# A change to a kernel

A Trainium2 kernel in raw Bass. Each change is traced through the code before it is run; then its result is given, and at the end why.

## The inputs

The reference program's inputs, by name, type and shape:

~~~text
x: float32 [6250, 256]
src: int32 [100000]
dst: int32 [100000]
L0_gnn_weight: float32 [256, 256]
L0_gnn_attn_l: float32 [4, 64]
L0_gnn_attn_r: float32 [4, 64]
L0_ffn_router_w: float32 [8, 256]
L0_ffn_w1: float32 [8, 256, 256]
L0_ffn_b1: float32 [8, 256]
L0_ffn_w2: float32 [8, 256, 256]
L0_ffn_b2: float32 [8, 256]
~~~

## The kernel

This version passes the check below. Parts that the changes do not touch are left out, as marked.

~~~python
import itertools
import concourse.bass as bass
from concourse import mybir
from contextlib import ExitStack
N, D, H, C, E = 6250, 256, 4, 64, 8
P = 128
KT = D // P
TILES = -(-N // P)
GT = 7
GROUPS = TILES // GT
LAST = N - (P - 1) * TILES
TAIL = N - (TILES - 1) * P
EPS = 1e-5
SLOPE = 0.01
SPLIT = 64.0
UNSPLIT = 1.0 / (SPLIT * SPLIT)
H_SPLIT = 8.0
H_UNSPLIT = 1.0 / (H_SPLIT * SPLIT)
# ... lines 19 to 22 left out
RING = 2 * GT
# ... lines 24 to 26 left out
EXT = D + 2 * H
EARLY = 3
XT_RING = 3
PACE = 5
HEAD_PIECES = 2
VARS = 2 * GT + GT
XPAIRS = -(-GT // 2)
assert HEAD_PIECES + 2 * GROUPS == PIECES
EDGES = 100000
assert P * TILES <= EDGES
assert TILES == GROUPS * GT and 0 < LAST < TILES and TAIL <= P
# ... lines 38 to 51 left out
NP = len(PAIRS)
# ... lines 53 to 60 left out
X2_RING = 4
SCATTER_LAG = 7
PACK = 4
WORDS = -(-TILES // PACK)
EXTRA_WORDS = -(-EXTRAS // PACK)
# ... lines 66 to 71 stand in the diff
    ALU = mybir.AluOpType
    ACT = mybir.ActivationFunctionType
    X = mybir.AxisListType.X
    ENG = mybir.EngineType
    table = nc.dram_tensor("token_table", (P * TILES, ROW), fp32, kind="Internal").ap()
    ctx = ExitStack()
    with ctx:
        def sb(name, shape, dt=fp32):
            return ctx.enter_context(nc.sbuf_tensor(name, shape, dt))
        def sem(name):
            return ctx.enter_context(nc.semaphore(name))
        def sems(name, n):
            return [sem(f"{name}{i}") for i in range(n)]
        bank = [ctx.enter_context(nc.psum_tensor(f"bank{i}", [P, 512], fp32)) for i in range(8)]
        ident = sb("ident", [P, P])
        before = sb("before", [P, P])
        before16 = sb("before16", [P, P], fp16)
        ones16 = sb("ones16", [P, P], fp16)
# ... lines 90 to 104 left out
        eights = sb("eights", [P, P], fp16)
# ... lines 106 to 120 left out
        b2_in = sb("b2_in", [64, E, D])
        b2_hi = sb("b2_hi", [64, E, D], fp16)
        b2_parts = sb("b2_parts", [P, E, D], fp16)
        w_hi = [sb(f"w{n}_hi", [P, E, KT, D], fp16) for n in (1, 2)]
        w_lo = [sb(f"w{n}_lo", [P, E, KT, D], fp16) for n in (1, 2)]
# ... lines 126 to 141 left out
        hot = work[:, 0:n_hot].bitcast(fp16).rearrange("p (t n) -> p t n", t=TILES)
        at = n_hot
        tile_val = work[:, at:at + n_val].bitcast(fp16).rearrange("p (t n q) -> p t n q", t=TILES, n=2)
        at += n_val
        tile_hot = work[:, at:at + n_val // 2 + 1].bitcast(fp16)[:, 0:n_val].rearrange("p (t q) -> p t q", t=TILES)
        at += n_val // 2 + 1
        picked = work[:, at:at + TILES * NP].rearrange("p (t n) -> p t n", t=TILES)
# ... lines 149 to 152 left out
        x2T = work[:, at:at + X2_RING * D].bitcast(fp16).rearrange("p (r h d) -> p r h d", r=X2_RING, h=2)
# ... lines 154 to 179 left out
        gap = sb("gap", [P, GT])
        gap_exp = sb("gap_exp", [P, GT])
        gap_sum = sb("gap_sum", [P, GT])
        share = sb("share", [P, 2, GT])
# ... lines 184 to 191 stand in the diff
        totals = sb("totals", [NP, P])
        start_row = sb("start_row", [P, NP])
        start_col = sb("start_col", [NP, 1])
        place = sb("place", [P, TILES])
# ... lines 196 to 213 left out
        h_hi = sb("h_hi", [P, RINGS, D], fp16)
        h_lo = sb("h_lo", [P, RINGS, D], fp16)
        s_const = sem("constants_made")
# ... lines 217 to 220 left out
        s_small = sem("small_inputs_loaded")
# ... lines 222 to 232 left out
        s_b2_hi = sem("second_biases_hi")
# ... lines 234 to 240 left out
        s_xT = sem("edge_tile_in_sbuf")
        s_proj = sem("edge_tile_projected")
        s_xta = sem("projection_in_sbuf")
# ... lines 244 to 249 left out
        s_logit = sem("logits_done")
        s_scaled = sem("logits_scaled")
        s_gap = sem("logit_gap")
        s_gapexp = sem("logit_gap_exp")
# ... lines 254 to 260 stand in the diff
        v_r = sem("vector_route_chain")
        v_s = sem("vector_stats_chain")
        s_total = sem("totals_done")
        s_totals_sb = sem("totals_in_sbuf")
        s_start = sem("starts_done")
# ... lines 266 to 304 left out
            def ready(self):
                at_least(self.eng, self.s, self.n)
            def __call__(self, ins):
                self.n += 1
                return ins.then_inc(self.s, 1)
        def x_rows(ap, g):
            return ap[0:(P - 1) * TILES, :].rearrange("(p t) d -> p t d", t=TILES)[:, g * GT:(g + 1) * GT, :]
# ... lines 312 to 317 stand in the diff
            return range(HEAD_PIECES + 2 * g, HEAD_PIECES + 2 * g + 2)
        def piece(n):
            return n % 2, n // 2
        def load_edges(eng, n, edge):
# ... lines 322 to 337 left out
        def _(sp):
# ... lines 339 to 359 left out
            for n in pieces_of(0):
# ... lines 361 to 365 left out
            for g in range(GROUPS):
                if g + 1 < GROUPS:
# ... lines 368 to 370 left out
                if g + 1 < GROUPS:
                    for n in pieces_of(g + 1):
                        load_piece(n)
            store(GROUPS - 1)
# ... lines 375 to 377 left out
        def _(pool):
            nc.gpsimd.memset(ident[:], 1.0).then_inc(s_const, 1)
            nc.gpsimd.memset(before[:], 1.0).then_inc(s_const, 1)
            nc.gpsimd.memset(spare[:], 1.0).then_inc(s_const, 1)
            nc.gpsimd.memset(b2_parts[:], 0.0).then_inc(s_const, 1)
            nc.gpsimd.memset(eights[:], 0.0).then_inc(s_const, 1)
            nc.gpsimd.memset(ones16[:], 1.0).then_inc(s_const, 1)
            pool.wait_ge(s_const, 1)
            nc.gpsimd.affine_select(out=ident[:], in_=ident[:], compare_op=ALU.is_equal, fill=0.0, base=0,
                                    pattern=[[-1, P]], channel_multiplier=1).then_inc(s_const, 1)
# ... lines 388 to 397 left out
            for t in range(GT):
                gather(t)
                if t == 0:
                    pool.wait_ge(s_const, 2)
                    nc.gpsimd.affine_select(out=before[:], in_=before[:], compare_op=ALU.is_gt, fill=0.0, base=0,
                                            pattern=[[1, P]], channel_multiplier=-1).then_inc(s_const, 1)
                if t == 1:
                    nc.gpsimd.iota(token[:], pattern=[[1, TILES]], base=0, channel_multiplier=TILES,
                                   allow_small_or_imprecise_dtypes=True).then_inc(s_const, 1)
            for t in range(GT, GT + EARLY):
                gather(t)
            for g in range(GROUPS):
                for t in range((g + 1) * GT + EARLY, min((g + 2) * GT + EARLY, TILES)):
                    gather(t)
                if g == 0:
                    nc.gpsimd.iota(iota[:], pattern=[[1, P]], base=0, channel_multiplier=0,
                                   allow_small_or_imprecise_dtypes=True).then_inc(s_const, 1)
                    nc.gpsimd.iota(iota_p[:], pattern=[[1, 1]], base=0, channel_multiplier=1,
                                   allow_small_or_imprecise_dtypes=True).then_inc(s_const, 1)
                    nc.gpsimd.iota(iota_tile[:], pattern=[[P, TILES]], base=0, channel_multiplier=0,
                                   allow_small_or_imprecise_dtypes=True).then_inc(s_const, 1)
# ... lines 419 to 435 left out
            pool.wait_ge(s_store[0], 16 * ((GROUPS + 1) // 2))
            pool.wait_ge(s_store[1], 16 * (GROUPS // 2))
# ... lines 438 to 445 left out
        def _(act):
# ... lines 447 to 450 left out
            act.dma_start(router_in[:], router_w).then_inc(s_small, 16)
            act.dma_start(b1_in[:], b1.rearrange("e (h f) -> (e h) f", h=KT)).then_inc(s_small, 16)
            for part in (0, 32):
                act.dma_start(b2_in[part:part + 1, :, :], b2.rearrange("(o e) d -> o e d", o=1)).then_inc(s_small, 16)
            def piece_hi(n):
                which, e = piece(n)
                act.wait_ge(s_stage[n % STAGE], 16 * (n // STAGE + 1))
                nc.scalar.activation(w_hi[which][:, e, :, :].rearrange("p k n -> p (k n)"), stage[:, n % STAGE, :],
                                     ACT.Copy, scale=SPLIT).then_inc(s_piece_hi, 1)
            def edge_to_sbuf(t):
                act.wait_ge(s_tr, t + 1)
                nc.scalar.copy(xT[:, t % XT_RING, :, :, :].rearrange("p n k c -> p (n k c)"), bank[t % 2][:]).then_inc(s_xT, 1)
            def projection_to_sbuf(t):
# ... lines 464 to 467 left out
                nc.scalar.copy(xta[:, g % 2, t % GT, :], bank[2 + t % 2][:, 0:EXT]).then_inc(s_xta, 1)
            def edge_exp(g):
                act.wait_ge(s_shift, g + 1)
                nc.scalar.activation(expo[:], shifted[:], ACT.Exp).then_inc(s_exp, 1)
# ... lines 472 to 475 left out
                nc.scalar.copy(x1T[:, begin:end, :, :].rearrange("p t k c -> p (t k c)"),
                               bank[4 + (g * XPAIRS + n) % 2][:, 0:(end - begin) * D]).then_inc(s_x1sb, 1)
            def roots(g):
                act.wait_ge(s_var, g + 1)
# ... lines 480 to 485 stand in the diff
            ring_end = RING * 2 * D
            x_end = ring_end + 2 * GT * D
            def clear(begin, end):
                nc.scalar.activation(flat_acc[:, begin:end].rearrange("p (n c) -> p n c", c=P),
                                     ident[:].unsqueeze(1).to_broadcast([P, (end - begin) // P, P]), ACT.Copy, scale=0.0).then_inc(s_zero, 1)
            act.wait_ge(s_mid, 1)
            for k in range(KT):
                last = nc.scalar.copy(w_ext[:, k, 0:D], bank[4 + k][:, 0:D])
            last.then_inc(s_mid_sb, 1)
            for n in range(HEAD_PIECES):
                piece_hi(n)
            act.wait_ge(s_const, 3)
# ... lines 498 to 503 left out
                    projection_to_sbuf(t - 1)
            projection_to_sbuf(GT - 1)
            for g in range(GROUPS):
                more = g + 1 < GROUPS
# ... lines 508 to 550 stand in the diff
            for g in range(GROUPS):
                act.wait_ge(s_tiled, g + 1)
                nc.scalar.activation(tile_val[:, g * GT:(g + 1) * GT, 0, :], tile_hot[:, g * GT:(g + 1) * GT, :], ACT.Copy,
                                     scale=iota_p[:, 0:1]).then_inc(s_val_p, 1)
                if g in ON_ACT:
                    for t in range(g * GT, (g + 1) * GT):
                        last = nc.scalar.activation(tile_val[:, t, 1, :], tile_hot[:, t, :], ACT.Copy, scale=float(t))
                    last.then_inc(s_val_act, 1)
            act.wait_ge(s_order, 1)
            nc.scalar.copy(order_t[:], bank[1][0:2 * TILES, 0:P]).then_inc(s_order_t, 1)
            def sorted_normal(k):
                act.wait_ge(s_rows[k % ROWS_RING], 16 * (k // ROWS_RING + 1))
                row = rows[:, k % ROWS_RING, :]
                nc.scalar.activation(x2[:, k % X2_RING, :], row[:, 0:D], ACT.Identity,
                                     bias=row[:, SHIFT:SHIFT + 1], scale=row[:, RSTD:RSTD + 1]).then_inc(s_x2, 1)
            def sorted_hi(k):
                act.wait_ge(s_back, k + 1)
                nc.scalar.activation(x2T[:, k % X2_RING, 0, :], bank[6 + k % 2][:, 0:D], ACT.Copy, scale=SPLIT).then_inc(s_sx_hi, 1)
            def hidden(i, bias_of):
# ... lines 570 to 572 left out
                for f in range(KT):
                    last = nc.scalar.activation(h32[:, i % RINGS, f * P:(f + 1) * P], bank[i % RINGS][:, f * P:(f + 1) * P], ACT.Gelu,
                                                bias=bias_of(f), scale=UNSPLIT)
                last.then_inc(s_gelu, 1)
            def hidden_hi(i):
                act.wait_ge(s_gelu, i + 1)
                nc.scalar.activation(h_hi[:, i % RINGS, :], h32[:, i % RINGS, :], ACT.Copy, scale=H_SPLIT).then_inc(s_hhi, 1)
            experts = {}
            def load_experts():
                _, words = nc.values_load_multi_w_load_instructions(
# ... lines 583 to 611 left out
        def _(dve):
            setup = Chain(dve, v_setup)
            nc.vector.memset(centre_off[:], -1.0 / D)
            dve.wait_ge(s_const, 7)
            nc.vector.tensor_scalar(centre[:], ident[:], -1.0 / D, None, ALU.add).then_inc(s_centre, 1)
# ... lines 617 to 625 left out
                nc.vector.memset(steps_uv[0:1, n:n + 1], float(PAIRS[n][0] - a + E * (PAIRS[n][1] - b)))
            for n in range(PACK):
                nc.vector.memset(six_bits[:, :, n], float(64 ** n))
            nc.vector.memset(expert_parts[:], 0.0)
            nc.vector.memset(extra_parts[:], 0.0)
# ... lines 631 to 638 stand in the diff
            dve.sem_inc(s_memsets, 1)
            def piece_lo(n):
                which, e = piece(n)
                dve.wait_ge(s_piece_hi, n + 1)
                nc.vector.scalar_tensor_tensor(out=w_lo[which][:, e, :, :].rearrange("p k n -> p (k n)"), in0=stage[:, n % STAGE, :],
                                               scalar=SPLIT, in1=w_hi[which][:, e, :, :].rearrange("p k n -> p (k n)"),
                                               op0=ALU.mult, op1=ALU.subtract).then_inc(s_piece_lo, 1)
            edge, route, stat = Chain(dve, v_e), Chain(dve, v_r), Chain(dve, v_s)
            wide = [P, GT, E]
            powers = power2[:].unsqueeze(1).to_broadcast(wide)
            def attention_columns():
                dve.wait_ge(s_attn, 32)
                dve.wait_ge(s_mid_sb, 1)
                for n, to in enumerate((w_ext[:, :, D:D + H], w_left[:])):
                    setup.ready()
                    setup(nc.vector.tensor_tensor(attn_prod[:], w_ext[:, :, 0:D].rearrange("p k (h c) -> p k h c", h=H),
                                                  attn[:, n, :, :].unsqueeze(1).to_broadcast([P, KT, H, C]), ALU.mult))
                    setup.ready()
                    setup(nc.vector.tensor_reduce(to, attn_prod[:], X, ALU.add))
                setup.ready()
# ... lines 659 to 667 left out
            def second_biases():
                dve.wait_ge(s_b2_hi, 1)
                setup(nc.vector.scalar_tensor_tensor(out=b2_parts[32:33, :, :].rearrange("p e d -> p (e d)"),
                                                     in0=b2_in[32:33, :, :].rearrange("p e d -> p (e d)"), scalar=SPLIT,
                                                     in1=b2_hi[32:33, :, :].rearrange("p e d -> p (e d)"),
                                                     op0=ALU.mult, op1=ALU.subtract))
            def early_constants():
                dve.wait_ge(s_const, 9)
                setup(nc.vector.tensor_scalar(valid[:], token[:], float(N), None, ALU.is_lt))
                setup(nc.vector.tensor_copy(before16[:], before[:]))
                setup.ready()
                setup(nc.vector.tensor_scalar(shift_out[:], valid[:], 8192.0, -8192.0, ALU.mult, ALU.add))
                dve.sem_inc(s_memsets, 1)
            def pick_constants():
                dve.wait_ge(s_const, 12)
                both = slice(0, 2 * TILES)
                setup(nc.vector.tensor_scalar(part_of[:], iota_p[both, :], float(TILES), None, ALU.is_ge))
                setup.ready()
                setup(nc.vector.scalar_tensor_tensor(out=tile_row[:], in0=part_of[:], scalar=-float(TILES), in1=iota_p[both, :],
                                                     op0=ALU.mult, op1=ALU.add))
                setup(nc.vector.tensor_scalar(tile_step[:], part_of[:], 1.0 - TILES, float(TILES), ALU.mult, ALU.add))
                setup.ready()
                setup(nc.vector.tensor_scalar(pick[:, 0:TILES], iota[both, 0:TILES], tile_row[:, 0:1], tile_step[:, 0:1],
                                              ALU.is_equal, ALU.mult))
            def edge_stats(t):
                dve.wait_ge(s_gather[t % RING], 32 * (t // RING + 1))
                nc.vector.bn_stats(stats[:, t % GT, :], xds[:, t % RING, 0, :])
                nc.vector.bn_stats(stats[:, GT + t % GT, :], xds[:, t % RING, 1, :]).then_inc(s_stat, 1)
            def variances(first, last, tiles):
# ... lines 697 to 708 left out
                nc.vector.tensor_tensor(var[:, these], spread[:, these], apart[:, these], ALU.add).then_inc(s_var, 1)
            def step(g):
                now, past, more = g < GROUPS, g > 0, g + 1 < GROUPS
                b, q = g % 2, 1 - g % 2
                first, last = 0 if now else 2 * GT, VARS
                nxt = (g + 1) * GT
                mine = pair_hot[:, (g - 1) * GT:g * GT, :]
                dve.wait_ge(s_root, g + 1)
                edge(nc.vector.reciprocal(base[:, first:last], root[:, first:last]))
                edge.ready()
                edge(nc.vector.scalar_tensor_tensor(out=newton[:, first:last], in0=base[:, first:last], scalar=-0.5,
                                                    in1=base[:, first:last], op0=ALU.mult, op1=ALU.mult))
                if more:
                    edge_stats(nxt)
                edge.ready()
                edge(nc.vector.tensor_tensor(newton[:, first:last], newton[:, first:last], var[:, first:last], ALU.mult))
                if past:
                    dve.wait_ge(s_logit, g)
                edge.ready()
                edge(nc.vector.scalar_tensor_tensor(out=rstd[:, first:last], in0=newton[:, first:last], scalar=1.5,
                                                    in1=base[:, first:last], op0=ALU.add, op1=ALU.mult))
                if now:
                    dve.wait_ge(s_xta, nxt)
                edge.ready()
                if now:
                    edge(nc.vector.tensor_tensor(scaled[:], xta[:, b, :, D:EXT].rearrange("p t (n h) -> p t n h", n=2),
                                                 rstd[:, 0:2 * GT].rearrange("p (n t) -> p t n", n=2).unsqueeze(3).to_broadcast([P, GT, 2, H]),
                                                 ALU.mult))
                if past:
                    nc.vector.tensor_tensor(logit[:], logit_bank(g - 1), rstd[:, 2 * GT:VARS].unsqueeze(2).to_broadcast(wide),
                                            ALU.mult).then_inc(s_scaled, 1)
                    nc.vector.tensor_copy(row_out[:, q, :, RSTD], rstd[:, 2 * GT:VARS])
                if now:
                    edge.ready()
                    edge(nc.vector.tensor_tensor(score[:], scaled[:, :, 0, :], scaled[:, :, 1, :], ALU.add))
                if past:
                    dve.wait_ge(s_scaled, g)
                    route(nc.vector.tensor_reduce(best[:, 0, :], logit[:], X, ALU.max))
                    nc.vector.scalar_tensor_tensor(out=row_out[:, q, :, SHIFT], in0=mean2[:], scalar=-0.5,
                                                   in1=rstd[:, 2 * GT:VARS], op0=ALU.mult, op1=ALU.mult)
                if now:
# ... lines 750 to 752 left out
                if past:
                    route.ready()
                    route(nc.vector.tensor_tensor(hit[:], logit[:], best[:, 0, :].unsqueeze(2).to_broadcast(wide), ALU.is_equal))
                if now:
                    edge.ready()
                    edge(nc.vector.tensor_reduce(top[:], lrelu[:], X, ALU.max))
                if past:
                    route.ready()
                    route(nc.vector.tensor_tensor(hit[:], hit[:], powers, ALU.mult))
                if now:
                    edge.ready()
                    nc.vector.tensor_tensor(shifted[:], lrelu[:], top[:].unsqueeze(2).to_broadcast([P, GT, H]),
                                            ALU.subtract).then_inc(s_shift, 1)
                if past:
                    route.ready()
# ... lines 768 to 775 stand in the diff
                                                         in0=chosen[:, 0, :, :].rearrange("p t e -> p (t e)"), scalar=LOW,
                                                         in1=logit[:].rearrange("p t e -> p (t e)"), op0=ALU.mult, op1=ALU.add))
                if now:
                    dve.wait_ge(s_exp, g + 1)
                    edge(nc.vector.tensor_reduce(total[:], expo[:], X, ALU.add))
                if past:
                    route.ready()
                    route(nc.vector.tensor_reduce(best[:, 1, :], rest[:], X, ALU.max))
                if now:
                    edge.ready()
                    edge(nc.vector.reciprocal(total[:], total[:]))
                if past:
                    route.ready()
                    nc.vector.tensor_tensor(gap[:], best[:, 1, :], best[:, 0, :], ALU.subtract).then_inc(s_gap, 1)
                    route(nc.vector.tensor_tensor(hit[:], rest[:], best[:, 1, :].unsqueeze(2).to_broadcast(wide), ALU.is_equal))
                if now:
                    edge.ready()
                    edge(nc.vector.tensor_tensor(total[:], total[:], rstd[:, 0:GT], ALU.mult))
                if past:
                    route.ready()
                    route(nc.vector.tensor_tensor(hit[:], hit[:], powers, ALU.mult))
                if now:
                    edge.ready()
                    edge(nc.vector.tensor_tensor(alpha[:], expo[:], total[:].unsqueeze(2).to_broadcast([P, GT, H]), ALU.mult))
                if past:
                    route.ready()
                    route(nc.vector.tensor_reduce(key[:, 1, :], hit[:], X, ALU.max))
                if now:
# ... lines 804 to 809 stand in the diff
                    nc.vector.tensor_tensor(chosen[:, 1, :, :], powers, key[:, 1, :].unsqueeze(2).to_broadcast(wide), ALU.is_equal)
                    if g * GT > LAST:
                        route.ready()
                        route(nc.vector.tensor_tensor(code[:], code[:], valid[:, (g - 1) * GT:g * GT], ALU.mult))
                    route.ready()
                    nc.vector.tensor_tensor(mine, pair_code[:].unsqueeze(1).to_broadcast([P, GT, NP]),
                                            code[:].unsqueeze(2).to_broadcast([P, GT, NP]), ALU.is_equal).then_inc(s_hot, 1)
# ... lines 817 to 831 stand in the diff
                    edge.ready()
                    nc.vector.tensor_tensor(row_out[:, b, :, 0:D].rearrange("p t (h c) -> p t h c", h=H),
                                            xres[:, b, :, :].rearrange("p t (h c) -> p t h c", h=H),
                                            message[:].unsqueeze(2).to_broadcast([P, GT, H, C]), ALU.add).then_inc(s_x1, 1)
                if more:
                    for t in range(2, 5):
                        edge_stats(nxt + t)
                if now:
# ... lines 840 to 843 left out
                if more:
                    edge_stats(nxt + 5)
                if more:
                    edge_stats(nxt + 6)
                if now:
# ... lines 849 to 855 stand in the diff
                    dve.wait_ge(s_rank, g)
                    nc.vector.tensor_tensor(ranked[:], rank_bank, mine, ALU.mult).then_inc(s_ranked, 1)
                    route.ready()
                    route(nc.vector.reciprocal(gap_sum[:], gap_sum[:]))
                    dve.wait_ge(s_ranked, g)
                    nc.vector.tensor_reduce(rank[:, (g - 1) * GT:g * GT], ranked[:], X, ALU.add)
                    route.ready()
                    nc.vector.tensor_scalar(share[:, 0, :], gap_sum[:], H_UNSPLIT, None, ALU.mult)
                    route(nc.vector.scalar_tensor_tensor(out=share[:, 1, :], in0=gap_exp[:], scalar=H_UNSPLIT, in1=gap_sum[:],
                                                         op0=ALU.mult, op1=ALU.mult))
                    route.ready()
                    for n in range(2):
                        ins = nc.vector.tensor_tensor(weighted[:, n, :, :], chosen[:, n, :, :],
                                                      share[:, n, :].unsqueeze(2).to_broadcast(wide), ALU.mult)
                    route(ins)
                    route.ready()
                    nc.vector.tensor_tensor(row_out[:, q, :, COMB:COMB + E], weighted[:, 0, :, :], weighted[:, 1, :, :],
                                            ALU.add).then_inc(s_comb, 1)
            attention_columns()
            edge_stats(0)
            for n in range(HEAD_PIECES):
                piece_lo(n)
            edge_stats(1)
            small_inputs()
            for t in range(2, GT):
                edge_stats(t)
                if t == 3:
                    router_columns()
            variances(0, 2 * GT, GT)
            early_constants()
            for g in range(GROUPS + 1):
# ... lines 887 to 905 stand in the diff
            order_chain(nc.vector.tensor_reduce(place[:], picked[:], X, ALU.add))
            cuts.ready()
            cuts(nc.vector.tensor_scalar(cut_tile[:], cut_tile[:], ROUND, None, ALU.add))
            order_chain.ready()
            order_chain(nc.vector.tensor_tensor(place[:], place[:], rank[:], ALU.add))
            cuts.ready()
            cuts(nc.vector.tensor_scalar(cut_tile[:], cut_tile[:], ROUND, None, ALU.subtract))
            order_chain.ready()
            order_chain(nc.vector.tensor_scalar(tile_of[:], place[:], 1.0 / P, 127.0 / 256.0, ALU.mult, ALU.subtract))
            cuts.ready()
            nc.vector.tensor_scalar(cut_begun[:], cut_tile[0:NP, :], float(P), start_col[:, 0:1], ALU.mult, ALU.is_ge).then_inc(s_cut, 1)
            order_chain.ready()
            order_chain(nc.vector.tensor_scalar(tile_of[:], tile_of[:], ROUND, None, ALU.add))
            cuts(nc.vector.scalar_tensor_tensor(out=cut_lane[:], in0=cut_tile[:], scalar=-float(P), in1=start_row[0:2 * TILES, :],
                                                op0=ALU.mult, op1=ALU.add))
            order_chain.ready()
            order_chain(nc.vector.tensor_scalar(tile_of[:], tile_of[:], ROUND, None, ALU.subtract))
            order_chain.ready()
            order_chain(nc.vector.scalar_tensor_tensor(out=lane_of[:], in0=tile_of[:], scalar=-float(P), in1=place[:],
                                                       op0=ALU.mult, op1=ALU.add))
            def mark_tiles(g):
                sl = slice(g * GT, (g + 1) * GT)
                nc.vector.tensor_tensor(tile_hot[:, sl, :], iota[:, 0:TILES].unsqueeze(1).to_broadcast([P, GT, TILES]),
                                        tile_of[:, sl].unsqueeze(2).to_broadcast([P, GT, TILES]), ALU.is_equal).then_inc(s_tiled, 1)
# ... lines 930 to 932 left out
            order_chain.ready()
            mark_tiles(0)
            for g in range(GROUPS):
                sl = slice(g * GT, (g + 1) * GT)
                if g + 1 < GROUPS:
                    mark_tiles(g + 1)
                if g not in ON_ACT:
                    dve.wait_ge(s_tiled, g + 1)
                    nc.vector.tensor_tensor(tile_val[:, sl, 1, :], tile_hot[:, sl, :],
                                            iota[:, sl].unsqueeze(2).to_broadcast([P, GT, TILES]), ALU.mult).then_inc(s_val_t, 1)
                nc.vector.tensor_tensor(hot[:, sl, :], iota[:].unsqueeze(1).to_broadcast([P, GT, P]),
                                        lane_of[:, sl].unsqueeze(2).to_broadcast([P, GT, P]), ALU.is_equal).then_inc(s_hotted, 1)
                cuts.ready()
                if g == 0:
                    dve.wait_ge(s_cut_n, 1)
                    cuts(nc.vector.tensor_tensor(cut_new[:], bank[3][0:2 * TILES, 0:NP], seen[:], ALU.is_gt))
                if g == 1:
                    cuts(nc.vector.scalar_tensor_tensor(out=cut_new[:], in0=cut_lane[:], scalar=0.0, in1=cut_new[:],
                                                        op0=ALU.is_gt, op1=ALU.mult))
                if g == 2:
                    cuts(nc.vector.scalar_tensor_tensor(out=cut_new[:], in0=cut_tile[:], scalar=-float(DUMMY), in1=cut_new[:],
                                                        op0=ALU.add, op1=ALU.mult))
                if g == 3:
                    cuts(nc.vector.tensor_scalar(cut_new[:], cut_new[:], float(DUMMY), None, ALU.add))
                if g == 0:
                    dve.wait_ge(s_parts, 1)
                    cuts(nc.vector.tensor_reduce(expert_sums[:], expert_parts[:], X, ALU.add))
                if g == 1:
                    nc.vector.tensor_copy(expert_of[:], expert_sums[:]).then_inc(s_uv_sb, 1)
                if g == 4:
                    cuts(nc.vector.tensor_tensor(extra_parts[:].rearrange("p w n -> p (w n)")[:, 0:EXTRAS], cut_new[0:1, 1:NP],
# ... lines 964 to 976 left out
            def load_experts():
                _, words = nc.values_load_multi_w_load_instructions(
# ... lines 979 to 985 left out
            def load_tiles():
                _, words = nc.values_load_multi_w_load_instructions(
# ... lines 988 to 991 left out
            def extra_normal(k):
                dve.wait_ge(s_rows[k % ROWS_RING], 16 * (k // ROWS_RING + 1))
                row = rows[:, k % ROWS_RING, :]
                nc.vector.tensor_scalar(x2[:, k % X2_RING, :], row[:, 0:D], row[:, RSTD:RSTD + 1], row[:, SHIFT:SHIFT + 1],
                                        ALU.mult, ALU.add).then_inc(s_x2_new, 1)
# ... lines 997 to 1059 left out
        def _(pe):
            pe.wait_ge(s_centre, 1)
            pe.wait_ge(s_w_raw, 16)
            for k in range(KT):
                for m in range(KT):
                    last = nc.tensor.matmul(bank[4 + k][:, 0:D], (centre if k == m else centre_off)[:], w_raw[:, m, :],
                                            start=(m == 0), stop=(m == KT - 1))
            last.then_inc(s_mid, 1)
            def edge_transpose(t):
                pe.wait_ge(s_gather[t % RING], 32 * (t // RING + 1))
                for n in range(2):
                    for k in range(KT):
                        last = nc.tensor.transpose(bank[t % 2][:, (n * KT + k) * P:(n * KT + k + 1) * P],
                                                   xds[:, t % RING, n, k * P:(k + 1) * P], ident[:])
                last.then_inc(s_tr, 1)
            def project(t):
                pe.wait_ge(s_xT, t + 1)
                at_least(pe, s_xta, t - 1)
# ... lines 1078 to 1080 left out
                for k in range(KT):
                    last = nc.tensor.matmul(bank[2 + t % 2][:, D + H:EXT], xT[:, t % XT_RING, 1, k, :], w_left[:, k, :],
                                            start=(k == 0), stop=(k == KT - 1))
                last.then_inc(s_proj, 1)
            def x1_transpose(g, n, begin, end):
# ... lines 1086 to 1089 left out
                for t in range(begin, end):
                    for k in range(KT):
                        last = nc.tensor.transpose(bank[4 + (g * XPAIRS + n) % 2][:, ((t - begin) * KT + k) * P:((t - begin) * KT + k + 1) * P],
                                                   row_out[:, g % 2, t, k * P:(k + 1) * P], ident[:])
                last.then_inc(s_x1tr, 1)
            def router(g, n, begin, end):
# ... lines 1096 to 1098 left out
                for t in range(begin, end):
                    for k in range(KT):
                        last = nc.tensor.matmul(logit_bank(g)[:, t, :], x1T[:, t, k, :], router_t[:, k, :],
                                                start=(k == 0), stop=(k == KT - 1))
                if end == GT:
                    last.then_inc(s_logit, 1)
            def count_pairs(g):
                pe.wait_ge(s_hot, g + 1)
                at_least(pe, s_ranked, g)
# ... lines 1108 to 1119 stand in the diff
                for k in range(KT):
                    nc.tensor.transpose(bank[6][:, k * E:(k + 1) * E], router_in[:, k * P:(k + 1) * P], ident[0:E, 0:E])
                nc.tensor.transpose(bank[6][:, 16:16 + E * KT], b1_in[:], ident[0:E * KT, 0:E * KT])
                last = nc.tensor.matmul(bank[6][0:NP, 32:33], steps_uv[:], one[:], start=True, stop=True)
                last.then_inc(s_turned, 1)
            def centre_router():
                pe.wait_ge(s_router_in, 1)
                for k in range(KT):
                    for m in range(KT):
                        last = nc.tensor.matmul(bank[7][:, k * E:(k + 1) * E], (centre if k == m else centre_off)[:], router_raw[:, m, :],
                                                start=(m == 0), stop=(m == KT - 1))
                last.then_inc(s_router, 1)
# ... lines 1132 to 1144 left out
            for g in range(GROUPS):
                more = g + 1 < GROUPS
                nxt = (g + 1) * GT
                if more:
                    edge_transpose(nxt)
# ... lines 1150 to 1157 stand in the diff
                        edge_transpose(nxt + GT - 1)
                if more:
                    project(nxt + GT - 2)
# ... lines 1161 to 1172 stand in the diff
            nc.tensor.matmul(bank[3][0:2 * TILES, 0:NP], ones_row[:], cut_begun[:], start=True, stop=True).then_inc(s_cut_n, 1)
            for g in range(GROUPS):
                pe.wait_ge(s_hotted, g + 1)
                if g in ON_ACT:
                    pe.wait_ge(s_val_act, sum(n <= g for n in ON_ACT))
                else:
                    pe.wait_ge(s_val_t, sum(n <= g and n not in ON_ACT for n in range(GROUPS)))
                pe.wait_ge(s_val_p, g + 1)
                for t in range(g * GT, (g + 1) * GT):
                    last = nc.tensor.matmul(bank[1][0:2 * TILES, 0:P], tile_val[:, t, :, :].rearrange("p n q -> p (n q)"), hot[:, t, :],
                                            start=(t == 0), stop=(t == TILES - 1))
            last.then_inc(s_order, 1)
# ... lines 1185 to 1190 stand in the diff
                else:
                    pe.wait_ge(s_x2, k - EXTRAS + 1)
                for c in range(KT):
                    last = nc.tensor.transpose(bank[6 + k % 2][:, c * P:(c + 1) * P], x2[:, k % X2_RING, c * P:(c + 1) * P], ident[:])
                last.then_inc(s_back, 1)
# ... lines 1196 to 1207 left out
            def second_bias(i):
                k, n = ITEMS[i]
                if n is None:
                    return b2_parts[:, NEW[k + 1], :]
                return b2_parts[:, bass.ds(experts[k - EXTRAS][n], 1), :].rearrange("p e n -> p (e n)")
# ... lines 1213 to 1216 left out
            def first(i, j):
                r = ITEMS[i][0] % X2_RING
                for f in range(KT):
                    parts = [(lo, half, c) for c in range(KT) for lo, half in ((0, 0), (0, 1), (1, 0))]
                    for m, (lo, half, c) in enumerate(parts):
                        last = nc.tensor.matmul(bank[i % RINGS][:, f * P:(f + 1) * P], first_weights(i, lo, c, f),
# ... lines 1223 to 1226 left out
                last.then_inc(s_h, 1)
            def second(i, j):
# ... lines 1229 to 1232 left out
                for m, (h, lo, c) in enumerate(parts):
# ... lines 1234 to 1236 left out
                    last = nc.tensor.matmul(y, h[:, i % RINGS, c * P:(c + 1) * P], second_weights(i, lo, c),
                                            start=False, stop=(m == len(parts) - 1))
                last.then_inc(s_y, 1)
            experts = {}
            def load_experts():
                _, words = nc.values_load_multi_w_load_instructions(
# ... lines 1243 to 1293 left out
~~~

## The check

Each version is built for the chip and then run in the instruction-level simulator with its race detector on. The run must end, and the outputs must be finite and agree with the reference within bounds. A version can fail by a data race, a semaphore race, a deadlock, NaN or inf, wrong values, a read of memory that it has not written, or a refusal by the build. The simulator fills memory that was never written with NaN and refuses most reads of bytes that still belong to an earlier tile.

## Change 1, to the kernel above

~~~diff
--- before.py
+++ after.py
@@ -66,6 +66,7 @@
 LAG = 2
 ON_ACT = (0, 1, 3, 4)
 RINGS = 3
+WARM = (10, 9, 12, 8, 14)
 def build(nc, x, src, dst, weight, attn_l, attn_r, router_w, w1, b1, w2, b2, out):
     fp32, fp16 = mybir.dt.float32, mybir.dt.float16
     i32, u32 = mybir.dt.int32, mybir.dt.uint32
@@ -184,8 +185,6 @@
         weighted = sb("weighted", [P, 2, GT, E])
         code = sb("code", [P, GT])
         pair_hot = sb("pair_hot", [P, TILES, NP], fp16)
-        group_sum = sb("group_sum", [P, NP])
-        running = sb("running", [P, GROUPS + 1, NP], fp16)
         ranked = sb("ranked", [P, GT, NP])
         rank = sb("rank", [P, TILES])
         spare_out = sb("spare_out", [P, 1])
@@ -254,7 +253,6 @@
         s_comb = sem("combine_ready")
         s_store = sems("rows_stored", 2)
         s_hot = sem("pairs_marked")
-        s_running = sem("pairs_counted")
         s_rank = sem("ranks_done")
         s_ranked = sem("ranks_read")
         v_e = sem("vector_edge_chain")
@@ -312,6 +310,7 @@
         def logit_bank(g):
             return bank[6][:, (g % 2) * 64:(g % 2) * 64 + GT * E].rearrange("p (t e) -> p t e", e=E)
         rank_bank = bank[7][:, 0:GT * NP].rearrange("p (t n) -> p t n", n=NP)
+        starts = bank[1][:, 0:GROUPS * NP].rearrange("p (g n) -> p g n", n=NP)
         def pairs_of_tiles():
             return [(b, min(b + 2, GT)) for b in range(0, GT, 2)]
         def pieces_of(g):
@@ -480,6 +479,13 @@
                 only = slice(2 * GT, VARS) if g == GROUPS else slice(0, VARS)
                 nc.scalar.activation(root[:, only], var[:, only], ACT.Sqrt).then_inc(s_root, 1)
                 nc.scalar.activation(spare[:, 1:2], spare[:, 0:1], ACT.Exp)
+            def second_biases():
+                act.wait_ge(s_small, 16 * 4)
+                act.wait_ge(s_const, 4)
+                nc.scalar.activation(b2_hi[32:33, :, :].rearrange("p e d -> p (e d)"), b2_in[32:33, :, :].rearrange("p e d -> p (e d)"),
+                                     ACT.Copy, scale=SPLIT).then_inc(s_b2_hi, 1)
+                nc.scalar.activation(b2_parts[0:1, :, :].rearrange("p e d -> p (e d)"), b2_in[0:1, :, :].rearrange("p e d -> p (e d)"),
+                                     ACT.Copy, scale=SPLIT)
             def gap_to_exp(g):
                 act.wait_ge(s_gap, g + 1)
                 nc.scalar.activation(gap_exp[:], gap[:], ACT.Exp).then_inc(s_gapexp, 1)
@@ -508,43 +514,44 @@
                 nxt = (g + 1) * GT
                 if more:
                     edge_to_sbuf(nxt)
+                if g == 0:
+                    edge_exp(g)
+                    second_biases()
+                if more:
                     edge_to_sbuf(nxt + 1)
                     projection_to_sbuf(nxt)
-                edge_exp(g)
+                else:
+                    for n in pieces_of(g):
+                        piece_hi(n)
+                if g > 0:
+                    edge_exp(g)
                 if more:
                     edge_to_sbuf(nxt + 2)
                     projection_to_sbuf(nxt + 1)
                 if g > 0:
                     gap_to_exp(g - 1)
                 nc.scalar.activation(spare[:, 1:2], spare[:, 0:1], ACT.Sqrt)
-                if g == GROUPS - 1:
-                    act.wait_ge(s_small, 16 * 4)
-                    act.wait_ge(s_const, 4)
-                    nc.scalar.activation(b2_parts[0:1, :, :].rearrange("p e d -> p (e d)"), b2_in[0:1, :, :].rearrange("p e d -> p (e d)"),
-                                         ACT.Copy, scale=SPLIT)
-                    nc.scalar.activation(b2_hi[32:33, :, :].rearrange("p e d -> p (e d)"), b2_in[32:33, :, :].rearrange("p e d -> p (e d)"),
-                                         ACT.Copy, scale=SPLIT).then_inc(s_b2_hi, 1)
                 if more:
                     for t in range(3, GT - 1):
                         edge_to_sbuf(nxt + t)
                         projection_to_sbuf(nxt + t - 1)
-                for n in pieces_of(g):
-                    piece_hi(n)
-                if not more:
+                if more:
+                    for n in pieces_of(g):
+                        piece_hi(n)
+                else:
                     act.wait_ge(s_stat, TILES)
-                    for n in range(2):
-                        clear(n * ring_end // 2, (n + 1) * ring_end // 2)
+                    clear(0, ring_end // 2)
                 for n, (begin, end) in enumerate(pairs_of_tiles()):
                     x1_to_sbuf(g, n, begin, end)
                     if n == 1 and more:
                         edge_to_sbuf(nxt + GT - 1)
-                if not more:
-                    clear(ring_end, x_end)
                 roots(g + 1)
                 if more:
                     projection_to_sbuf(nxt + GT - 2)
                     projection_to_sbuf(nxt + GT - 1)
+            clear(ring_end // 2, ring_end)
             gap_to_exp(GROUPS - 1)
+            clear(ring_end, x_end)
             act.wait_ge(s_comb, GROUPS)
             clear(x_end, (TILES + 1) * D)
             nc.scalar.activation(spare_out[:], iota_p[:, 0:1], ACT.Gelu)
@@ -631,8 +638,6 @@
             nc.vector.memset(seen[:, 0:1], float(NP))
             for j in range(1, NP):
                 nc.vector.memset(seen[:, j:j + 1], float(SEEN[j - 1] + 1))
-            setup(nc.vector.memset(running[:, 0, :], 0.0))
-            setup.ready()
             for part in (0, 32):
                 setup(nc.vector.memset(eights[part:part + 1, :], H_SPLIT))
             setup.ready()
@@ -768,8 +773,11 @@
                     route(nc.vector.tensor_reduce(key[:, 0, :], hit[:], X, ALU.max))
                     route.ready()
                     route(nc.vector.tensor_tensor(chosen[:, 0, :, :], powers, key[:, 0, :].unsqueeze(2).to_broadcast(wide), ALU.is_equal))
-                if more:
+                if more and past:
                     edge_stats(nxt + 1)
+                if not more and now:
+                    for n in pieces_of(g):
+                        piece_lo(n)
                 if past:
                     route.ready()
                     route(nc.vector.scalar_tensor_tensor(out=rest[:].rearrange("p t e -> p (t e)"),
@@ -804,6 +812,9 @@
                     edge.ready()
                     nc.vector.tensor_tensor(prod[:], xta[:, b, :, 0:D].rearrange("p t (h c) -> p t h c", h=H),
                                             alpha[:].unsqueeze(3).to_broadcast([P, GT, H, C]), ALU.mult).then_inc(s_prod, 1)
+                if not past:
+                    second_biases()
+                    edge_stats(nxt + 1)
                 if past:
                     route.ready()
                     route(nc.vector.tensor_tensor(code[:], key[:, 0, :], key[:, 1, :], ALU.add))
@@ -817,15 +828,9 @@
                 if now:
                     dve.wait_ge(s_prod, g + 1)
                     edge(nc.vector.tensor_tensor(half_sum[:], prod[:, :, 0:2, :], prod[:, :, 2:4, :], ALU.add))
-                if past:
-                    dve.wait_ge(s_hot, g)
-                    route(nc.vector.tensor_reduce(group_sum[:], mine.rearrange("p t n -> p n t"), X, ALU.add))
                 if now:
                     edge.ready()
                     edge(nc.vector.tensor_tensor(message[:], half_sum[:, :, 0, :], half_sum[:, :, 1, :], ALU.add))
-                if past:
-                    route.ready()
-                    nc.vector.tensor_tensor(running[:, g, :], running[:, g - 1, :], group_sum[:], ALU.add).then_inc(s_running, 1)
                 if now:
                     dve.wait_ge(s_x[b], x_count(g))
                     at_least(dve, s_store[b], 16 * (g // 2))
@@ -849,7 +854,7 @@
                     variances(0 if more else 2 * GT, VARS, min(nxt + GT, TILES))
                 if past and not now:
                     dve.wait_ge(s_total, 1)
-                    nc.vector.tensor_copy(totals[:], bank[4][0:NP, 0:P]).then_inc(s_totals_sb, 1)
+                    nc.vector.tensor_copy(totals[:], bank[0][0:NP, 0:P]).then_inc(s_totals_sb, 1)
                 if past:
                     dve.wait_ge(s_gapexp, g)
                     route(nc.vector.tensor_scalar(gap_sum[:], gap_exp[:], 1.0, None, ALU.add))
@@ -887,19 +892,19 @@
                 step(g)
                 if g == 1:
                     pick_constants()
-                if g < GROUPS:
+                if g < GROUPS - 1:
                     for n in pieces_of(g):
                         piece_lo(n)
-                if g == GROUPS - 1:
-                    second_biases()
             setup.ready()
             order_chain, cuts = Chain(dve, v_o), Chain(dve, v_c)
             order_chain(nc.vector.tensor_tensor(rank[:], rank[:], shift_out[:], ALU.add))
             dve.wait_ge(s_start, 1)
-            order_chain(nc.vector.tensor_copy(start_row[:], bank[5][:, 0:NP]))
-            order_chain(nc.vector.tensor_copy(start_col[:], bank[5][0:NP, 32:33]))
-            order_chain.ready()
-            order_chain(nc.vector.tensor_tensor(picked[:], pair_hot[:], start_row[:].unsqueeze(1).to_broadcast([P, TILES, NP]), ALU.mult))
+            order_chain(nc.vector.tensor_tensor(picked[:].rearrange("p (g t) n -> p g t n", g=GROUPS),
+                                                pair_hot[:].rearrange("p (g t) n -> p g t n", g=GROUPS),
+                                                starts.unsqueeze(2).to_broadcast([P, GROUPS, GT, NP]), ALU.mult))
+            cuts(nc.vector.tensor_copy(start_row[:], starts[:, 0, :]))
+            cuts(nc.vector.tensor_copy(start_col[:], bank[5][0:NP, 0:1]))
+            cuts.ready()
             cuts(nc.vector.tensor_scalar(cut_tile[:], start_row[0:2 * TILES, :], 1.0 / P, 127.0 / 256.0, ALU.mult, ALU.subtract))
             nc.vector.tensor_scalar(begun[:], iota_tile[0:NP, :], start_col[:, 0:1], None, ALU.is_ge).then_inc(s_begun, 1)
             order_chain.ready()
@@ -1108,12 +1113,23 @@
                 mine = pair_hot[:, g * GT:(g + 1) * GT, :]
                 nc.tensor.matmul(rank_bank.rearrange("p t n -> p (t n)"), before16[:], mine.rearrange("p t n -> p (t n)"),
                                  start=True, stop=False)
-                nc.tensor.matmul(rank_bank, ones16[:], running[:, g, :].unsqueeze(1).to_broadcast([P, GT, NP]), start=False, stop=False)
                 for t in range(GT - 1):
                     last = nc.tensor.matmul(rank_bank[:, t + 1:GT, :], ones16[:],
                                             pair_hot[:, g * GT + t, :].unsqueeze(1).to_broadcast([P, GT - 1 - t, NP]),
                                             start=False, stop=(t == GT - 2))
                 last.then_inc(s_rank, 1)
+            def total_pairs(g):
+                for t in range(g * GT, (g + 1) * GT):
+                    last = nc.tensor.matmul(bank[0][0:NP, 0:P], pair_hot[:, t, :], ones16[:], start=(t == 0), stop=(t == TILES - 1))
+                    if g + 1 < GROUPS:
+                        nc.tensor.matmul(starts[:, g + 1:GROUPS, :], ones16[:],
+                                         pair_hot[:, t, :].unsqueeze(1).to_broadcast([P, GROUPS - 1 - g, NP]),
+                                         start=(t == 0), stop=False)
+                if g == GROUPS - 1:
+                    last.then_inc(s_total, 1)
+            def keep_clock(n):
+                for _ in range(n):
+                    nc.tensor.matmul(bank[2][:, 0:4 * P], ones16[:], ones16[:].unsqueeze(1).to_broadcast([P, 4, P]), start=True, stop=True)
             def turn_small_inputs():
                 pe.wait_ge(s_small, 16 * 4)
                 pe.wait_ge(s_memsets, 1)
@@ -1150,8 +1166,18 @@
                     for t in range(1, GT - 1):
                         edge_transpose(nxt + t)
                         project(nxt + t - 1)
+                else:
+                    pe.wait_ge(s_xT, TILES)
+                    pe.wait_ge(s_hot, GROUPS - 2)
+                    for n in range(GROUPS - 2):
+                        total_pairs(n)
+                    keep_clock(WARM[0])
                 if g > 0:
                     count_pairs(g - 1)
+                if not more:
+                    total_pairs(GROUPS - 2)
+                    pe.wait_ge(s_xta, TILES)
+                    keep_clock(WARM[1])
                 for n, (begin, end) in enumerate(pairs_of_tiles()):
                     x1_transpose(g, n, begin, end)
                     if n == 1 and more:
@@ -1161,12 +1187,16 @@
                     project(nxt + GT - 1)
                 for n, (begin, end) in enumerate(pairs_of_tiles()):
                     router(g, n, begin, end)
-            pe.wait_ge(s_running, GROUPS)
-            nc.tensor.matmul(bank[4][0:NP, 0:P], running[:, GROUPS, :], ones16[:], start=True, stop=True).then_inc(s_total, 1)
+            keep_clock(WARM[2])
+            pe.wait_ge(s_hot, GROUPS)
+            total_pairs(GROUPS - 1)
             count_pairs(GROUPS - 1)
             pe.wait_ge(s_totals_sb, 1)
-            nc.tensor.matmul(bank[5][:, 0:NP], totals[:], before[0:NP, 0:NP], start=True, stop=True)
-            nc.tensor.matmul(bank[5][0:NP, 32:33], before[0:NP, 0:NP], totals[:, 0:1], start=True, stop=True).then_inc(s_start, 1)
+            nc.tensor.matmul(starts[:, 0, :], totals[:], before[0:NP, 0:NP], start=True, stop=True)
+            nc.tensor.matmul(starts[:, 1:GROUPS, :], totals[:], before[0:NP, 0:NP].unsqueeze(1).to_broadcast([NP, GROUPS - 1, NP]),
+                             start=False, stop=True)
+            nc.tensor.matmul(bank[5][0:NP, 0:1], before[0:NP, 0:NP], totals[:, 0:1], start=True, stop=True).then_inc(s_start, 1)
+            keep_clock(WARM[3])
             pe.wait_ge(s_begun, 1)
             nc.tensor.matmul(bank[6][0:1, 0:TILES], col_uv[:], begun[:], start=True, stop=True).then_inc(s_uv, 1)
             pe.wait_ge(s_cut, 1)
@@ -1185,6 +1215,7 @@
             pe.wait_ge(s_order_t, 1)
             pe.wait_ge(s_pick, 1)
             nc.tensor.matmul(bank[4][:, 0:PICKS], order_t[:], pick[:], start=True, stop=True).then_inc(s_picked, 1)
+            keep_clock(WARM[4])
             def sorted_transpose(k):
                 if k < EXTRAS:
                     pe.wait_ge(s_x2_new, k + 1)
~~~

### Trace

1. Hunks in order.
   - `WARM` is added. `group_sum`, `running` and `s_running` go.
   - `starts` is a view of bank 1.
   - ACT gains `second_biases` (`b2_hi`, `b2_parts`, `s_b2_hi`), moved from the last group to group 0.
   - The ACT group loop is reordered: `piece_hi` of the last group moves ahead of `edge_exp`, and the clears are split differently (`s_zero`).
   - The memset of `running` goes.
   - In DVE `step`, `edge_stats(nxt + 1)` and `piece_lo` move, `second_biases` joins step 0, and the running sums go.
   - `totals` is read from bank 0.
   - The `picked` product reads `starts`; `start_col` comes from bank 5 column 0.
   - PE: `count_pairs` loses one matmul; `total_pairs` (banks 0 and 1) and `keep_clock` (bank 2) are new; the tail is rewritten.

2. Sizes. TILES = 49, GT = 7, GROUPS = 7. NP is set by `len(PAIRS)`, whose line is left out; even 28 pairs of 8 experts would give `starts` 196 fp32 columns, under the 512 of a bank. `WORDS` and the SBUF total are not enlarged, as two buffers leave.

3. Moved biases: can the early ACT block hang or read unwritten bytes? `act.wait_ge(s_small, 16 * 4)` matches the router, b1 and two b2 loads, 64 in all, all issued earlier on the ACT queue. `act.wait_ge(s_const, 4)` is the count used before. DVE follows with `dve.wait_ge(s_b2_hi, 1)` in step 0, after `dve.wait_ge(s_exp, g + 1)`. ACT runs `edge_exp(0)` and then `second_biases`, with no wait on that later DVE work. Closed.

4. Moved pieces: does step 6 cycle? DVE issues `shifted` with `s_shift`, then `piece_lo` waits for `s_piece_hi`. ACT does `piece_hi` before `edge_exp(6)`, so neither stands behind the other. The refill lines for `stage` are left out; the piece order is unchanged.

5. Clears: `s_zero` was raised 2 + 1 + 1 = 4 times and is still raised four times. The first clear keeps `act.wait_ge(s_stat, TILES)`; the second follows it on the same queue. The `ring_end` to `x_end` clear now follows `gap_to_exp(6)`, whose wait needs step 7, after DVE's last `xres` read in step 6.

6. Removed DVE wait `dve.wait_ge(s_hot, g)`: who ordered `mine`? Later `ranked` waits `s_rank`, and PE reached that through `pe.wait_ge(s_hot, g + 1)`. The final `picked` read comes after all of these. Closed.

7. Banks 0 and 1 in `total_pairs`: the last edge transposes are tile 48 in bank 0 and tile 47 in bank 1. ACT reads them in `edge_to_sbuf`, which raises `s_xT`. The new `pe.wait_ge(s_xT, TILES)` asks for 49, so both reads are complete. `pe.wait_ge(s_hot, GROUPS - 2)` asks for 5, enough for groups 0 to 4. Closed.

8. Bank 2 in `keep_clock(WARM[0])`: who read it last? `project(t)` writes `bank[2 + t % 2]`; t = 48 is even, so the final projection lies in bank 2. ACT reads it with `nc.scalar.copy(xta[:, g % 2, t % GT, :], bank[2 + t % 2][:, 0:EXT]).then_inc(s_xta, 1)`, bringing `s_xta` to 49.

9. What does PE know when the ten matmuls onto `bank[2][:, 0:4 * P]` begin?
   - `project(48)` was issued in iteration 5; its `at_least(pe, s_xta, t - 1)` gives 47 reads at most, so tile 48's is not included.
   - The routers of group 5 need `x1T` copies. On ACT these are `x1_to_sbuf(5, ...)`, issued before `roots(6)`, `projection_to_sbuf(47)` and `projection_to_sbuf(48)`. The exact wait lines of `router` are left out, but its printed input `x1T` precedes the read in question.
   - `s_xT` = 49 comes from `edge_to_sbuf(48)` inside the same x1 loop at n = 1, also earlier than `projection_to_sbuf(48)`.
   - `s_hot` = 5 is raised by DVE in step 5, which waited for `s_xta` = 42 only. Step 6, the one that waits for 49, raises `s_hot` to 6.

10. Does a later line close it? `pe.wait_ge(s_xta, TILES)` exists, but it stands after `total_pairs(GROUPS - 2)`, before `WARM[1]`. The ten `WARM[0]` matmuls and `count_pairs(5)` come first in the PE stream. So PE writing all 512 columns of bank 2 is unordered with ACT reading columns 0 to EXT of bank 2. The Trainium skill's PSUM page states that a TensorE write and a ScalarE read of the same bank and quadrant at once is a collision. Even without overlap in time, the write may replace the projection of tile 48 by sums of ones. ACT must also pass `roots(6)`, which waits for DVE's `s_var`, so the window is real.

11. Tail of bank 1. `total_pairs` sets `start` at t = 0 for `starts[:, 1:7, :]`, then adds up to t = 41. The tail then issues `starts[:, 0, :]` with `start=True`, followed by `starts[:, 1:GROUPS, :]` with `start=False`. Does the second add to the counts? The Trainium skill's PSUM page says `first_mm` clears the written bits over the whole 2 KiB bank on the quadrants written. The output has 128 partitions, so all four quadrants are cleared. The next matmul finds clear bits in groups 1 to 6 and overwrites. The counts of earlier groups vanish; every group then starts at the same place, so `place` values collide. That would be a second fault.

12. Remaining places. `picked` has PSUM for one input only and `pair_hot` in SBUF, which VectorE allows. `cuts.ready()` covers `start_row` and `start_col`. The later order matmul reuses bank 1 only after `s_hotted`, which follows the DVE reads of `starts`. `keep_clock` for `WARM[1]` to `WARM[4]` meets no printed open reader of bank 2.

13. Two faults stand. The bank 2 write against the unread projection of tile 48 comes in iteration 6 on PE, with no printed wait ordering it, and is met before the tail. The lost prefix counts in bank 1 come later. The forecast is a data race on bank 2 first, with the bank 1 fault as the fallback.

Verdict before the run: it fails with a data race (chance of passing: 4 in 100).

### Result

The version failed with a data race.

~~~text
PsumBankConflict: PSUM bank conflict (core 0): PE WRITE(bank2) and the earlier Activation READ(bank2) both use PSUM bank 2, partitions 0-31, and nothing orders them: the earlier instruction is Activation instruction #180 and engine PE is only synchronized with Activation instructions through #176.
Prior Instruction I-1441 : ACT TensorCopy wait:S[edge_tile_projected]>=49 out=[dt.float32@work_set+3120:[[9072, 128], [1, 264]]] in=[dt.float32@bank2_set:[[512, 128], [1, 264]]]  update:S[projection_in_sbuf]++1
Current Instruction I-8257 :  PE Matmult out=[dt.float32@bank2_set:[[512, 128], [1, 512]]] in=[dt.float16@ones16_set:[[128, 128], [0, 4], [1, 128]], dt.float16@ones16_set:[[128, 128], [1, 128]]] start_tensor_calc=True stop_tensor_calc=True tile_size=(128, 128) tile_position=(0, 0) 
~~~

## Trying a fix

Steps 8 to 10 found it: Activation #180, I-1441, is tile 48's bank 2 copy under `s_proj` 49; PE, synchronized only through #176, reaches I-8257 in `keep_clock(WARM[0])` first. `pe.wait_ge(s_xta, TILES)` must precede it. Step 11's bit clearing is mended by issuing group 0 last.

~~~diff
--- before.py
+++ after.py
@@ -1172,4 +1172,5 @@
                     for n in range(GROUPS - 2):
                         total_pairs(n)
+                    pe.wait_ge(s_xta, TILES)
                     keep_clock(WARM[0])
                 if g > 0:
@@ -1177,5 +1178,4 @@
                 if not more:
                     total_pairs(GROUPS - 2)
-                    pe.wait_ge(s_xta, TILES)
                     keep_clock(WARM[1])
                 for n, (begin, end) in enumerate(pairs_of_tiles()):
@@ -1193,7 +1193,7 @@
             count_pairs(GROUPS - 1)
             pe.wait_ge(s_totals_sb, 1)
-            nc.tensor.matmul(starts[:, 0, :], totals[:], before[0:NP, 0:NP], start=True, stop=True)
             nc.tensor.matmul(starts[:, 1:GROUPS, :], totals[:], before[0:NP, 0:NP].unsqueeze(1).to_broadcast([NP, GROUPS - 1, NP]),
                              start=False, stop=True)
+            nc.tensor.matmul(starts[:, 0, :], totals[:], before[0:NP, 0:NP], start=True, stop=True)
             nc.tensor.matmul(bank[5][0:NP, 0:1], before[0:NP, 0:NP], totals[:, 0:1], start=True, stop=True).then_inc(s_start, 1)
             keep_clock(WARM[3])
~~~

The earlier wait orders all 49 projection reads before the first full write of bank 2. It should not deadlock: `project(48)` is issued in iteration 5, and `roots(6)` needs only step 5's variances. In bank 1 groups 1 to 6 now add while their bits are set; the later start clears bits, not data. The left-out lines and the moved pieces remain the main risk. Chance of passing: 82 in 100.

The patched version passed the check.

The pass confirms that the earlier `pe.wait_ge(s_xta, TILES)` orders the bank 2 access without a deadlock; the patched version was not run on a chip. It cures the fault. It gives up letting the ten `WARM[0]` matmuls run ahead of the last projection copy; `count_pairs(5)` and `total_pairs(5)` could not do so before either, since `s_hot` reaches 6 only in DVE's step 6, after its wait for `s_xta` 49. Before `total_pairs(0)` the wait would also serve, holding more back. The swap in bank 1 was not tested alone, so its need is not proven.

## Why change 1 failed

The deciding rule is that PE and ACT must be ordered on one bank and quadrant; it is in the message and in the Trainium skill's PSUM page. Before the change no filler wrote bank 2 in the group loop. The tail's PE work stood behind `pe.wait_ge(s_running, GROUPS)`, a count reached in DVE's step 7, after step 6 had waited for all 49 copies.

A chip could be harmed by a collision, or by sums of ones replacing the projection before it is read.

The trace in hindsight. Steps 8 to 10 decided it, and they hold. The result settles the doubt of step 9 about the left-out `router` wait: PE's knowledge of ACT stopped short of the read. Step 5 rests on the left-out definitions of `flat_acc` and `xres` for which bytes each clear covers.

The second fault, step 11, follows from the zero-region rule; its effect was not run alone. The patched version avoids it by order: groups 1 to 6 add the start places made from `totals` while their bits are still set, and only then does the `start=True` matmul onto group 0 clear the bank's bits. That leaves the data of the other groups in place, and DVE's reads do not depend on the bits.

To carry over. When filler matmuls are added to keep PE busy, find the last accesses by other engines to the bank they overwrite and check that PE's waits before the first filler, directly or through another engine, cover their completion.
